# A change to a kernel

A Trainium2 kernel in raw Bass. Each change is traced through the code before it is run; then its result is given, and at the end why.

## The inputs

The reference program's inputs, by name, type and shape:

~~~text
x: float32 [32, 128, 128]
ctx_1024: float32 [32, 128, 128]
L0_xattn_Wq: float32 [128, 128]
L0_xattn_bq: float32 [128]
L0_xattn_Wk: float32 [128, 128]
L0_xattn_bk: float32 [128]
L0_xattn_Wv: float32 [128, 128]
L0_xattn_bv: float32 [128]
L0_xattn_Wo: float32 [128, 128]
L0_xattn_bo: float32 [128]
L0_ffn_conf_w: float32 [8, 128]
L0_ffn_conf_b: float32 [8]
L0_ffn_gate_w: float32 [8, 512, 128]
L0_ffn_up_w: float32 [8, 512, 128]
L0_ffn_down_w: float32 [8, 128, 512]
L0_ffn_wealth: float32 [8]
~~~

## The kernel

This version passes the check below. Parts that the changes do not touch are left out, as marked.

~~~python
from contextlib import ExitStack
import concourse.bass as bass
from concourse import mybir
ALU = mybir.AluOpType
ACT = mybir.ActivationFunctionType
AX_X = mybir.AxisListType.X
F32 = mybir.dt.float32
F16 = mybir.dt.float16
BF16 = mybir.dt.bfloat16
U32 = mybir.dt.uint32
# ... lines 11 to 17 stand in the diff
    E, _, I3 = w_pack.shape
    I = I3 // 3
    H, HD = 16, D // 16
    UB = 4
    UNITS = NB // UB
    UT = UB * L
# ... lines 24 to 30 stand in the diff
    NT = NB * L
    TB = 2
    TT = TB * P
    REGION = NT + TT
    ROW = D + 2
    TILES = (NT * TOP + E * (TT - 1)) // TT
# ... lines 37 to 39 left out
    with ExitStack() as ctx:
        def sb(name, shape, dt=F32):
            return ctx.enter_context(nc.sbuf_tensor(name, shape, dt))
        def sem(name):
            return ctx.enter_context(nc.semaphore(name))
        ident = sb("ident", [P, P])
# ... lines 46 to 52 stand in the diff
        eps = sb("eps", [P, UB])
        carrier = sb("carrier", [P, 5])
        iota8 = sb("iota8", [P, E])
        qk_s = sb("qk_s", [P, 2 * P + 2])
        Wk_s, Wq_s, bk_c, bq_c = qk_s[:, 0:P], qk_s[:, P:2 * P], qk_s[:, 2 * P:2 * P + 1], qk_s[:, 2 * P + 1:2 * P + 2]
        vo_s = sb("vo_s", [P, 4 * P + 3 * E])
        Wv_s, Wo_s, bv_b, bo_b = (vo_s[:, k * P:(k + 1) * P] for k in range(4))
        confT, cb_b, wealth_b = (vo_s[:, 4 * P + k * E:4 * P + (k + 1) * E] for k in range(3))
        bq_neg, bk_neg = sb("bq_neg", [P, 1]), sb("bk_neg", [P, 1])
        bq_one, bk_one = sb("bq_one", [P, 1]), sb("bk_one", [P, 1])
        x_all = sb("x_all", [P, NB, P])
        cT = [sb(f"cT{i}", [P, NCH, 2, CH]) for i in range(2)]
# ... lines 65 to 69 left out
        shift1 = sb("shift1", [P, UB])
        xhat = sb("xhat", [P, UB, P])
        xT = sb("xT", [P, UT])
# ... lines 73 to 88 stand in the diff
        ve2 = sb("ve2", [P, UB])
        nm2 = sb("nm2", [P, UB])
# ... lines 91 to 93 left out
        x2T = sb("x2T", [P, UT])
        conf = sb("conf", [P, UB, E])
        conf_e = sb("conf_e", [P, UB, E])
# ... lines 97 to 105 left out
        before = sb("before", [P, E], BF16)
        earlier = sb("earlier", [P, P], BF16)
# ... lines 108 to 140 left out
        xg_halves = xg[:].rearrange("p k s r -> p (k s r)").bitcast(F16).rearrange("p (k s r) -> p k s r", k=4, s=TB)
        xgT = sb("xgT", [P, 2, 2, TT], F16)
        y_to = sb("y_to", [P, 4, TB], U32)
        y_scale = sb("y_scale", [P, 4, TB])
        silu = sb("silu", [P, 2, HC * TT])
# ... lines 146 to 159 stand in the diff
        const_dve = sem("const_dve")
        x_loaded = [sem(f"x_loaded{i}") for i in range(2)]
# ... lines 162 to 164 left out
        mv1_done = sem("mv1_done")
        ve1_done = sem("ve1_done")
# ... lines 167 to 173 stand in the diff
        k_ps = sem("k_ps")
        v_ps = sem("v_ps")
# ... lines 176 to 194 stand in the diff
        ao_ps = sem("ao_ps")
        x1_done = sem("x1_done")
# ... lines 197 to 208 left out
        lg_ps = sem("lg_ps")
        lg_done = sem("lg_done")
        lg_exp = sem("lg_exp")
# ... lines 212 to 219 left out
        rows_to_done = sem("rows_to_done")
# ... lines 221 to 240 left out
        y_loaded = [sem(f"y_loaded{i}") for i in range(UNITS)]
        sum_done = sem("sum_done")
        out_done = sem("out_done")
        stored = sem("stored")
# ... lines 245 to 251 stand in the diff
                body(i * 2 + 1, 1)
                body(i * 2 + 2, 0)
            body(UNITS - 1, (UNITS - 1) % 2)
        def tiles(engine, step, ahead=0):
# ... lines 256 to 266 left out
        def first(u):
            return isinstance(u, int) and u == 0
        def last(u):
            return isinstance(u, int) and u == UNITS - 1
        @block.sync
        def _(sp):
# ... lines 273 to 297 left out
            for e in range(E):
                at = sp.value_load(pad_at[0:1, e:e + 1], min_val=e * REGION, max_val=e * REGION + NT)
# ... lines 300 to 302 left out
            def load_tile(i, k):
                at = sp.value_load(row_at[0:1, bass.ds(i, 1)], min_val=0, max_val=E * REGION)
# ... lines 305 to 315 left out
            for u in range(UNITS):
                sp.wait_ge(out_done, u + 1)
                sp.dma_start(out_tok[:, bass.ds(u * UB, UB), :], x_all[:, bass.ds(u * UB, UB), :]).then_inc(stored, 16)
            sp.wait_ge(stored, 16 * UNITS)
        @block.gpsimd
        def _(pool):
            n_made = [0]
            def made(ins):
                ins.then_inc(const_made, 1)
                n_made[0] += 1
                pool.wait_ge(const_made, n_made[0])
            def rstd(mv_done, mv, ve, nm, ve_done, rs, rs_done, shift, shift_done, u):
                pool.wait_ge(mv_done, UB * (u + 1))
                pool.tensor_tensor(nm[:], zero[:], mv[:, :, 0], ALU.subtract).then_inc(ve_done, 1)
                pool.tensor_tensor(ve[:], mv[:, :, 1], eps[:], ALU.add).then_inc(ve_done, 1)
                pool.wait_ge(ve_done, 2 * u + 2)
                pool.tensor_tensor(rs[:], ve[:], minus_half[:], ALU.pow).then_inc(rs_done, 1)
                pool.wait_ge(rs_done, u + 1)
# ... lines 334 to 350 stand in the diff
                pool.wait_ge(row_hi_done, u + 1)
                for s in range(TOP):
                    pool.tensor_tensor(row_halves[:, :, s, D:2 * D], x2hat[par][:], row_halves[:, :, s, 0:D], ALU.subtract).then_inc(row_lo_done, 1)
                if not first(u):
                    pool.wait_ge(id_next, u)
                pool.tensor_tensor(token_rows[:, :, :, D + 1], pair_id[:], unit_start[:], ALU.add).then_inc(row_id_done, 1)
            def dispatch(u, batches):
                if 0 in batches:
                    pool.wait_ge(row_lo_done, TOP * (u + 1))
                    pool.wait_ge(weights_done, TOP * (u + 1))
                    pool.wait_ge(rows_to_done, u + 1)
                    pool.wait_ge(row_id_done, u + 1)
                    pool.tensor_tensor(unit_start[:], unit_start[:], unit_ids[:], ALU.add).then_inc(id_next, 1)
                for b in batches:
                    for s in range(TOP):
                        pool.indirect_dma_start(by_expert, bass.IndirectOffsetOnAxis(ap=rows_to[:, s, b:b + 1], axis=0),
                                                token_rows[:, b, s, :], None).then_inc(dispatched, 16)
            def body(u, par):
                if not last(u):
                    front(u + 1)
                if not first(u):
# ... lines 372 to 384 stand in the diff
            made(pool.affine_select(ident[:], ones[:], [[1, P]], ALU.is_equal, 0.0, base=0, channel_multiplier=-1))
            made(pool.memset(minus_half[:], -0.5))
# ... lines 387 to 402 stand in the diff
            made(pool.affine_select(earlier[:], ones_b[:], [[1, P]], ALU.is_gt, 0.0, base=0, channel_multiplier=-1))
            made(pool.iota(region[:], [[REGION, E]], base=0, channel_multiplier=0, allow_small_or_imprecise_dtypes=True))
            made(pool.iota(pair_id[:], [[TOP * L, UB], [1, TOP]], base=0, channel_multiplier=TOP, allow_small_or_imprecise_dtypes=True))
            made(pool.iota(tile_no[:], [[1, SLOTS]], base=0, channel_multiplier=0, allow_small_or_imprecise_dtypes=True))
            made(pool.memset(before[:], 0.0))
            made(pool.memset(unit_ids[:], float(TOP * UT)))
# ... lines 409 to 418 stand in the diff
                body(i * 2, 0)
                body(i * 2 + 1, 1)
            body(UNITS - 2, 0)
            body(UNITS - 1, 1)
            dispatch(UNITS - 2, range(UB // 2))
# ... lines 424 to 427 left out
            def tile_step(i, k):
                if at_least(i, 1):
                    pool.wait_ge(y_done, TB * i)
                if before_end(i):
# ... lines 432 to 434 left out
                    pool.tensor_tensor(y_scale[:, k, :], xg[:, k, :, D], ones[:, 0:TB], ALU.mult).then_inc(y_to_done, 1)
# ... lines 436 to 444 left out
        def _(act):
            def weights(u, par, m):
                act.wait_ge(w_loaded[par], 16 * (u // 2) + 16)
                act.activation(w_hi[:, bass.ds(u * (3 * I) + m * I, I)], w_raw[par][:, m, :], ACT.Copy, scale=WSCALE).then_inc(whi_done, 1)
            def norm(dst, u, rs, shift, done):
                for b in range(UB):
                    act.activation(dst[:, b, :], x_all[:, bass.ds(u * UB + b, 1), :].rearrange("p o d -> p (o d)"),
                                   ACT.Identity, bias=shift[:, b:b + 1], scale=rs[:, b:b + 1]).then_inc(done, 1)
            def front_norm(u):
                act.wait_ge(shift1_done, u + 1)
                if not first(u):
                    act.wait_ge(xT_ps, u)
                norm(xhat, u, rstd1, shift1, xhat_done)
            def tail_norm(u, par):
                act.wait_ge(shift2_done, u + 1)
                norm(x2hat[par], u, rstd2, shift2, x2hat_done)
            def front_copy_x(u):
                act.wait_ge(xT_ps, u + 1)
                act.activation(xT[:], bank[0][:], ACT.Copy).then_inc(xT_copied, 1)
            def front_exp(u, m):
                ps, ready, bneg = ((bank[1], k_ps, bk_neg), (bank[0], q_ps, bq_neg))[m]
                act.wait_ge(ready, u + 1)
# ... lines 467 to 492 stand in the diff
            def tail_rows(u, par):
                act.wait_ge(x2hat_done, UB * (u + 1))
                if not first(u):
# ... lines 496 to 529 stand in the diff
                    tail_rows(u - 1, 1 - par)
            front_norm(0)
            front_copy_x(0)
# ... lines 533 to 544 stand in the diff
            tail_exp1(UNITS - 1)
            tail_rows(UNITS - 1, (UNITS - 1) % 2)
            tail_exp2(UNITS - 1)
            def results(i, kk):
# ... lines 549 to 552 left out
                for s in range(TB):
                    act.activation(y_sb[:, kk, s, :], bank[6 + kk % 2][:, s * P:(s + 1) * P], ACT.Copy,
                                   scale=y_scale[:, kk, s:s + 1]).then_inc(y_done, 1)
            def tile_step(i, k):
                if before_end(i):
                    for q in range(2):
# ... lines 559 to 561 left out
                        act.activation(silu[:, q, :], bank[q][:], ACT.Silu, scale=1.0 / WSCALE).then_inc(silu_done, 1)
# ... lines 563 to 575 left out
        def _(dve):
# ... lines 577 to 600 left out
            def elu_k(u, par):
                dve.wait_ge(exp_done, 2 * u + 1)
                dve.scalar_tensor_tensor(kT[:], bank[1][:], bk_one[:], expn[:, 0, :], ALU.add, ALU.max).then_inc(qk_done, 1)
# ... lines 604 to 632 stand in the diff
                for b in range(UB):
                    cols = slice(b * L, (b + 1) * L)
# ... lines 635 to 667 stand in the diff
                    ins.then_inc(router, 1)
                    step[0] = step[0] + 1
                    if wait:
                        dve.wait_ge(router, step[0])
                dve.wait_ge(lg_exp, u + 1)
# ... lines 673 to 679 left out
                dve.tensor_tensor(vdiff[:], top[:, :, 1], top[:, :, 0], ALU.subtract).then_inc(vdiff_done, 1)
                for b in range(UB):
                    done(dve.max_index(topi[:, b, :], top[:, b, :], bids[:, b, :]), wait=(b == UB - 1))
                for s in range(TOP):
                    done(dve.tensor_tensor(hot[:, s], iota8[:].unsqueeze(1).to_broadcast([P, UB, E]),
                                           topi[:, :, s:s + 1].to_broadcast([P, UB, E]), ALU.is_equal), wait=(s == 1))
                done(dve.tensor_tensor(chosen[:], hot[:, 0], hot[:, 1], ALU.add))
            def tail_weights(u):
# ... lines 688 to 697 left out
                dve.tensor_scalar(token_rows[:, :, 0, D], wts[:], 1.0 / WSCALE, None, ALU.mult).then_inc(weights_done, 1)
                dve.scalar_tensor_tensor(token_rows[:, :, 1, D], wts[:], 1.0 / WSCALE, vexp[:], ALU.mult, ALU.mult).then_inc(weights_done, 1)
            def tail_place(u):
                dve.wait_ge(rank_ps, u + 1)
                dve.tensor_tensor(rank[:], bank[7][:, 64:64 + UB * E].rearrange("p (b e) -> p b e", b=UB),
                                  region[:].unsqueeze(1).to_broadcast([P, UB, E]), ALU.add).then_inc(placing, 1)
                dve.tensor_reduce(chosen_sum[:], chosen[:].rearrange("p b e -> p e b"), AX_X, ALU.add).then_inc(placing, 1)
                dve.wait_ge(placing, 3 * u + 2)
                dve.tensor_tensor(place[:], hot[:], rank[:].unsqueeze(1).to_broadcast([P, TOP, UB, E]), ALU.mult).then_inc(placing, 1)
                dve.tensor_tensor(before[:], before[:], chosen_sum[:], ALU.add).then_inc(before_done, 1)
                dve.wait_ge(placing, 3 * u + 3)
                with nc.allow_low_precision(reason="a row's number is a whole number, exact in any of the types"):
                    dve.tensor_reduce(rows_to[:], place[:], AX_X, ALU.add).then_inc(rows_to_done, 1)
            def weights(u, par, m):
                dve.wait_ge(whi_done, 3 * u + m + 1)
                cols = bass.ds(u * (3 * I) + m * I, I)
                dve.scalar_tensor_tensor(w_lo[:, cols], w_raw[par][:, m, :], WSCALE, w_hi[:, cols], ALU.mult, ALU.subtract).then_inc(wlo_done, 1)
            def body(u, par):
                if not first(u):
# ... lines 717 to 758 stand in the diff
            for b_c, b_n, b_1 in ((bk_c, bk_neg, bk_one), (bq_c, bq_neg, bq_one)):
                dve.tensor_scalar(b_n[:], b_c, -1.0, None, ALU.mult).then_inc(const_dve, 1)
                dve.tensor_scalar(b_1[:], b_c, 1.0, None, ALU.add).then_inc(const_dve, 1)
            for i in range(2):
                dve.memset(Vexp[i][:], 0.0)
            dve.wait_ge(const_made, N_MADE)
            dve.tensor_reduce(headmask[:], headsel[:].rearrange("p r j -> p j r"), AX_X, ALU.add).then_inc(const_dve, 1)
# ... lines 766 to 782 stand in the diff
            n_table = [0]
            def entry(ins):
                ins.then_inc(table, 1)
# ... lines 786 to 789 left out
            dve.tensor_tensor(pad_at[:], count[:], region[0:1, :], ALU.add).then_inc(pad_at_done, 1)
# ... lines 791 to 836 left out
            for u in range(UNITS):
                dve.wait_ge(y_loaded[u], 16)
                xu = x_all[:, u * UB:(u + 1) * UB, :]
                dve.tensor_tensor(xu, xu, y_back[u % 2][:, u // 2, :, 0, :], ALU.add).then_inc(sum_done, 1)
                dve.wait_ge(sum_done, u + 1)
                dve.tensor_tensor(xu, xu, y_back[u % 2][:, u // 2, :, 1, :], ALU.add).then_inc(out_done, 1)
        @block.tensor
        def _(pe):
# ... lines 845 to 924 stand in the diff
                for b in range(UB):
                    ins = pe.transpose(bank[7][:, b * L:(b + 1) * L], x2hat[par][:, b, :], ident[:])
# ... lines 927 to 934 stand in the diff
                if not first(u):
                    pe.wait_ge(before_done, u)
                ps = bank[7][:, 64:64 + UB * E]
                pe.matmul(ps, earlier[:], chosen[:].rearrange("p b e -> p (b e)"), start=True, stop=False, skip_group_check=True)
                for b in range(UB - 1):
                    pe.matmul(ps[:, (b + 1) * E:].rearrange("p (n e) -> p n e", e=E), ones_b[:],
                              chosen[:, b:b + 1, :].to_broadcast([P, UB - 1 - b, E]), start=False, stop=False, skip_group_check=True)
                pe.matmul(ps.rearrange("p (b e) -> p b e", b=UB), ones_b[:], before[:].unsqueeze(1).to_broadcast([P, UB, E]),
                          start=False, stop=True, skip_group_check=True).then_inc(rank_ps, 1)
# ... lines 944 to 983 stand in the diff
            front_transpose_x(0)
# ... lines 985 to 995 stand in the diff
            tail_x2(UNITS - 1, (UNITS - 1) % 2)
            tail_logits(UNITS - 1)
            tail_rank(UNITS - 1)
            pe.wait_ge(before_done, UNITS)
            pe.matmul(bank[7][:, 96:96 + E], ones_b[:], before[:], start=True, stop=True).then_inc(count_ps, 1)
            def transposes(i, k):
# ... lines 1002 to 1004 left out
                for half in range(2):
                    for s in range(TB):
                        at = half * TB + s
                        ins = pe.transpose(bank[4 + k % 2][:, at * (P // 2):(at + 1) * (P // 2)].bitcast(F16),
                                           xg_halves[:, k % 4, s, half * P:(half + 1) * P], ident_h[:])
                ins.then_inc(xgT_ps, 1)
            def gate_up(i, k, col):
                pe.wait_ge(xgT_copied, i + 1)
                x_hi, x_lo = xgT[:, k % 2, 0, :], xgT[:, k % 2, 1, :]
                for q in range(2):
                    if at_least(i, 1):
                        pe.wait_ge(hid_done, 2 * i + q - 1)
                    for m, ready in ((0, gate_ps), (1, up_ps)):
                        for c in range(HC):
                            ps = bank[2 * m + q][:, c * TT:(c + 1) * TT]
# ... lines 1020 to 1022 left out
                            ins = pe.matmul(ps, w_lo[:, w], x_hi, start=False, stop=True, skip_group_check=True)
                        ins.then_inc(ready, 1)
            def down(i, k, col):
# ... lines 1026 to 1028 left out
                for c in range(IC):
                    w = bass.ds(col + (2 * I + c * P), P)
                    for s in range(TB):
                        ps = bank[6 + k % 2][:, s * P:(s + 1) * P]
# ... lines 1033 to 1035 left out
                        ins = pe.matmul(ps, hid_lo[:, k % 2, q, h], w_hi[:, w], start=False, stop=(c == IC - 1), skip_group_check=True)
# ... lines 1037 to 1066 left out
def kernel(**inputs):
# ... lines 1068 to 1073 left out
    half = length // 2
    def rows(name):
# ... lines 1076 to 1098 left out
~~~

## The check

Each version is built for the chip and then run in the instruction-level simulator with its race detector on. The run must end, and the outputs must be finite and agree with the reference within bounds. A version can fail by a data race, a semaphore race, a deadlock, NaN or inf, wrong values, a read of memory that it has not written, or a refusal by the build. The simulator fills memory that was never written with NaN and refuses most reads of bytes that still belong to an earlier tile.

## Change 1, to the kernel above

~~~diff
--- before.py
+++ after.py
@@ -11,7 +11,6 @@
 I32 = mybir.dt.int32
 P = 128
 WSCALE = 64.0
-KSCALE = 16.0
 EPS = 1e-5
 def attention_moe_kernel(nc, x_tok, ctx_dup, qk_pack, vo_pack, w_pack, out_tok):
     L, NB, D = x_tok.shape
@@ -24,7 +23,8 @@
     CH = 64
     NCH = UB * L // CH
     RG = 4
-    NBLK = 2 * RG
+    RJ = 2 * RG
+    SPAN = L + CH
     IC = I // P
     HC = IC // 2
     TOP = 2
@@ -46,7 +46,6 @@
         causal = sb("causal", [P, CH])
         headmask = sb("headmask", [P, 4])
         headsel = sb("headsel", [P, RG, 4])
-        blockdiag = sb("blockdiag", [P, P])
         ones = sb("ones", [P, P])
         minus_half = sb("minus_half", [P, UB])
         zero = sb("zero", [P, UB])
@@ -73,16 +72,10 @@
         expn = sb("expn", [P, 2, UT])
         qT = [sb(f"qT{i}", [P, UT]) for i in range(2)]
         kT = sb("kT", [P, UT])
-        q_hi, q_lo = ([sb(f"{n}{i}", [P, UT], F16) for i in range(2)] for n in ("q_hi", "q_lo"))
-        k_hi, k_lo = (sb(n, [P, UT], F16) for n in ("k_hi", "k_lo"))
-        k_scaled, q_scaled = (sb(n, [P, UT]) for n in ("k_scaled", "q_scaled"))
-        Khi, Klo = ([sb(f"{n}{i}", [P, NCH, 4, CH], F16) for i in range(2)] for n in ("Khi", "Klo"))
-        Vexp = [sb(f"Vexp{i}", [P, NCH, RG, 2, 32]) for i in range(2)]
-        Vtok = sb("Vtok", [CH, UB, P])
-        Ktok = sb("Ktok", [CH, UB, P])
-        state = [sb(f"state{i}", [P, UB, P]) for i in range(2)]
+        Kexp = [sb(f"Kexp{i}", [P, NCH, 4, CH]) for i in range(2)]
+        Vexp = [sb(f"Vexp{i}", [P, NCH, RJ, 32]) for i in range(2)]
         Z = sb("Z", [P, UT])
-        Pm = sb("Pm", [P, 4, UT])
+        Pm = sb("Pm", [P, 2, RJ, SPAN])
         oT = sb("oT", [P, UT])
         stats2 = sb("stats2", [P, UB, 6])
         mv2 = sb("mv2", [P, UB, 2])
@@ -146,14 +139,18 @@
         silu_warm = sb("silu_warm", [P, 1])
         hid = sb("hid", [P, 2, HC * TT])
         hid_hi = sb("hid_hi", [P, 2, 2, HC * TT], F16)
-        hid_lo = Klo[0][:].rearrange("p c j s -> p (c j s)").rearrange("p (k q t) -> p k q t", k=2, q=2)
+        hid_lo = Kexp[0][:].rearrange("p c j s -> p (c j s)").bitcast(F16)[:, 0:4 * HC * TT].rearrange("p (k q t) -> p k q t", k=2, q=2)
         y_sb = sb("y_sb", [P, 4, TB, P])
         BACK = UNITS // 2 * UB * TOP * P
         y_back = [w[:, 0:2 * BACK].bitcast(F32).rearrange("p (u b s d) -> p u b s d", u=UNITS // 2, b=UB, s=TOP)
                   for w in (w_hi, w_lo)]
         by_expert = nc.dram_tensor("by_expert", (E * REGION + TT, ROW), F32, kind="Internal").ap()
         by_token = nc.dram_tensor("by_token", (NT * TOP, D), F32, kind="Internal").ap()
-        bank = [ctx.enter_context(nc.psum_tensor(f"bank{i}", [P, 512], F32)) for i in range(8)]
+        low_banks = [ctx.enter_context(nc.psum_tensor(f"bank{i}", [P, 512], F32)) for i in range(2)]
+        scores4 = ctx.enter_context(nc.psum_tensor("scores4", [P, RG, 512], F32))
+        high_banks = [ctx.enter_context(nc.psum_tensor(f"bank{i}", [P, 512], F32)) for i in range(6, 8)]
+        bank = [b[:] for b in low_banks] + [scores4[:, r, :] for r in range(RG)] + [b[:] for b in high_banks]
+        score_groups = scores4[:, :, 0:2 * SPAN].rearrange("p r (j t) -> p r j t", j=2)
         qk_loaded = sem("qk_loaded")
         const_loaded = sem("const_loaded")
         const_made = sem("const_made")
@@ -167,7 +164,6 @@
         rstd1_done = sem("rstd1_done")
         shift1_done = sem("shift1_done")
         xhat_done = sem("xhat_done")
-        xb_done = sem("xb_done")
         xT_ps = sem("xT_ps")
         xT_copied = sem("xT_copied")
         q_ps = sem("q_ps")
@@ -176,19 +172,12 @@
         neg_done = sem("neg_done")
         exp_done = sem("exp_done")
         qk_done = sem("qk_done")
-        qkhi_done = sem("qkhi_done")
-        kmask_hi_done = sem("kmask_hi_done")
-        kmask_lo_done = sem("kmask_lo_done")
-        qkscaled_done = sem("qkscaled_done")
-        qklo_done = sem("qklo_done")
+        kexp_done = sem("kexp_done")
         vexp_done = sem("vexp_done")
-        ktok_ps = sem("ktok_ps")
-        ktok_copied = sem("ktok_copied")
-        state_ps = sem("state_ps")
-        state_done = sem("state_done")
         z_done = sem("z_done")
         scores_ps = sem("scores_ps")
-        p_done = sem("p_done")
+        diag_done = sem("diag_done")
+        off_done = sem("off_done")
         av_done = sem("av_done")
         o_done = sem("o_done")
         rz_done = sem("rz_done")
@@ -245,7 +234,7 @@
         block = ctx.enter_context(nc.Block())
         TABLE = 19
         ROWS_AT = 13
-        N_MADE = 24
+        N_MADE = 22
         def units(engine, body):
             body(0, 0)
             with engine.Fori(0, (UNITS - 2) // 2) as i:
@@ -334,17 +323,6 @@
                 pool.tensor_tensor(shift[:], nm[:], rs[:], ALU.mult).then_inc(shift_done, 1)
             def front(u):
                 rstd(mv1_done, mv1, ve1, nm1, ve1_done, rstd1, rstd1_done, shift1, shift1_done, u)
-            def front_low(u, par, m):
-                dst, src, hi = ((k_lo, k_scaled, k_hi), (q_lo[par], q_scaled, q_hi[par]))[m]
-                if m == 0 and not first(u):
-                    pool.wait_ge(kmask_lo_done, 4 * u)
-                pool.wait_ge(qkscaled_done, 2 * u + m + 1)
-                pool.wait_ge(qkhi_done, 2 * u + m + 1)
-                pool.tensor_tensor(dst[:], src[:], hi[:], ALU.subtract).then_inc(qklo_done, 1)
-            def front_bias(u):
-                pool.wait_ge(xhat_done, UB * (u + 1))
-                xu = x_all[:, bass.ds(u * UB, UB), :]
-                pool.tensor_tensor(xu, xu, bo_b.unsqueeze(1).to_broadcast([P, UB, P]), ALU.add).then_inc(xb_done, 1)
             def tail(u):
                 rstd(mv2_done, mv2, ve2, nm2, ve2_done, rstd2, rstd2_done, shift2, shift2_done, u)
             def tail_rows(u, par):
@@ -372,13 +350,8 @@
                     tail(u - 1)
                 if not (isinstance(u, int) and u < 2):
                     dispatch(u - 2, range(UB // 2))
-                if not last(u):
-                    front_low(u + 1, 1 - par, 0)
                 if not (isinstance(u, int) and u < 2):
                     dispatch(u - 2, range(UB // 2, UB))
-                if not last(u):
-                    front_low(u + 1, 1 - par, 1)
-                    front_bias(u + 1)
                 if not first(u):
                     tail_rows(u - 1, 1 - par)
             made(pool.memset(ones[:], 1.0))
@@ -387,16 +360,13 @@
             made(pool.memset(eps[:], EPS))
             made(pool.memset(zero[:], 0.0))
             front(0)
-            made(pool.memset(causal[:], 1.0 / (KSCALE * KSCALE)))
+            made(pool.memset(causal[:], 1.0))
             for half in range(2):
                 rows = slice(half * CH, half * CH + CH)
                 made(pool.affine_select(causal[rows, :], causal[rows, :], [[1, CH]], ALU.is_ge, 0.0, base=0, channel_multiplier=-1))
             ones_h = ones[:, 0:H].rearrange("p (r j) -> p r j", r=RG)
             made(pool.affine_select(headsel[:], ones_h, [[-4 * HD, RG], [-HD, 4]], ALU.is_ge, 0.0, base=0, channel_multiplier=1))
             made(pool.affine_select(headsel[:], headsel[:], [[4 * HD, RG], [HD, 4]], ALU.is_ge, 0.0, base=HD - 1, channel_multiplier=-1))
-            bd = blockdiag[:].rearrange("p (h k) -> p h k", h=H)
-            made(pool.affine_select(bd, ones[:].rearrange("p (h k) -> p h k", h=H), [[-HD, H], [0, HD]], ALU.is_ge, 0.0, base=0, channel_multiplier=1))
-            made(pool.affine_select(bd, bd, [[HD, H], [0, HD]], ALU.is_ge, 0.0, base=HD - 1, channel_multiplier=-1))
             made(pool.iota(iota8[:], [[1, E]], base=0, channel_multiplier=0, allow_small_or_imprecise_dtypes=True))
             made(pool.tensor_copy(ident_h[:], ident[:]))
             made(pool.memset(ones_b[:], 1.0))
@@ -409,10 +379,6 @@
             made(pool.memset(unit_start[:], 0.0))
             made(pool.memset(pad_row[:], 0.0))
             made(pool.memset(pad_row[:, D + 1:D + 2], FAR))
-            pool.wait_ge(const_loaded, 16)
-            front_bias(0)
-            front_low(0, 0, 0)
-            front_low(0, 0, 1)
             body(0, 0)
             body(1, 1)
             with pool.Fori(1, UNITS // 2 - 1) as i:
@@ -467,26 +433,19 @@
                 act.activation(expn[:, m, :], ps[:], ACT.Relu, bias=bneg[:], scale=-1.0).then_inc(neg_done, 1)
                 act.wait_ge(neg_done, 2 * u + m + 1)
                 act.activation(expn[:, m, :], expn[:, m, :], ACT.Exp, scale=-1.0).then_inc(exp_done, 1)
-            def front_high(u, par, m):
-                dst, src = ((k_hi, kT), (q_hi[par], qT[par]))[m]
-                act.wait_ge(qk_done, 2 * u + m + 1)
-                if m == 0 and not first(u):
-                    act.wait_ge(qklo_done, 2 * u - 1)
-                act.activation(dst[:], src[:], ACT.Copy, scale=KSCALE).then_inc(qkhi_done, 1)
-            def front_scale(u, par, m):
-                dst, src = ((k_scaled, kT), (q_scaled, qT[par]))[m]
-                act.wait_ge(qk_done, 2 * u + m + 1)
-                if not first(u):
-                    act.wait_ge(qklo_done, 2 * u + m - 1)
-                act.activation(dst[:], src[:], ACT.Copy, scale=KSCALE).then_inc(qkscaled_done, 1)
-            def front_keys_high(u, par):
-                act.wait_ge(qkhi_done, 2 * u + 1)
+            def front_keys(u, par):
+                act.wait_ge(qk_done, 2 * u + 1)
+                if not (isinstance(u, int) and u < 2):
+                    act.wait_ge(scores_ps, UB * (u - 1))
                 for j in range(4):
-                    act.activation(Khi[par][:, :, j, :], k_hi[:].rearrange("p (c s) -> p c s", s=CH), ACT.Copy,
-                                   scale=headmask[:, j:j + 1]).then_inc(kmask_hi_done, 1)
-            def front_ktok(u):
-                act.wait_ge(ktok_ps, u + 1)
-                act.activation(Ktok[:].rearrange("p b d -> p (b d)"), bank[0][0:CH, :], ACT.Copy).then_inc(ktok_copied, 1)
+                    act.activation(Kexp[par][:, :, j, :], kT[:].rearrange("p (c s) -> p c s", s=CH), ACT.Copy,
+                                   scale=headmask[:, j:j + 1]).then_inc(kexp_done, 1)
+            def off_scores(u, b):
+                act.wait_ge(scores_ps, UB * u + b + 1)
+                if b >= 2 or not first(u):
+                    act.wait_ge(av_done, UB * u + b - 1)
+                act.activation(Pm[:, b % 2, :, CH:L].rearrange("p (r j) t -> p r j t", r=RG),
+                               score_groups[:, :, :, CH:L], ACT.Copy).then_inc(off_done, 1)
             def tail_x2(u, par):
                 act.wait_ge(x2T_ps, u + 1)
                 act.activation(x2T[:], bank[7][:], ACT.Copy).then_inc(x2T_copied, 1)
@@ -496,34 +455,33 @@
                     act.wait_ge(dispatched, 16 * UB * TOP * u)
                 act.activation(row_halves[:, :, :, 0:D], x2hat[par][:].unsqueeze(2).to_broadcast([P, UB, TOP, D]), ACT.Copy).then_inc(row_hi_done, 1)
             def tail_exp1(u):
-                act.wait_ge(lg_done, u + 1)
-                act.activation(conf_e[:], conf[:], ACT.Exp, scale=-1.0).then_inc(lg_exp, 1)
+                act.wait_ge(lg_ps, u + 1)
+                act.activation(conf_e[:], bank[7][:, 0:UB * E].rearrange("p (b e) -> p b e", b=UB), ACT.Exp, scale=-1.0).then_inc(lg_exp, 1)
             def tail_exp2(u):
                 act.wait_ge(vdiff_done, u + 1)
                 act.activation(vexp[:], vdiff[:], ACT.Exp).then_inc(vexp_act, 1)
             def body(u, par):
+                off_scores(u, 0)
                 weights(u, par, 0)
+                if not last(u):
+                    front_norm(u + 1)
+                off_scores(u, 1)
+                if not last(u):
+                    front_exp(u + 1, 0)
+                    front_copy_x(u + 1)
+                if not first(u):
+                    tail_norm(u - 1, 1 - par)
+                off_scores(u, 2)
+                if not last(u):
+                    front_exp(u + 1, 1)
+                if not first(u):
+                    tail_x2(u - 1, 1 - par)
+                if not last(u):
+                    front_keys(u + 1, 1 - par)
+                off_scores(u, 3)
+                if not first(u):
+                    tail_exp1(u - 1)
                 weights(u, par, 1)
-                if not last(u):
-                    front_norm(u + 1)
-                    front_copy_x(u + 1)
-                if not first(u):
-                    tail_norm(u - 1, 1 - par)
-                if not last(u):
-                    front_exp(u + 1, 0)
-                    front_exp(u + 1, 1)
-                if not first(u):
-                    tail_x2(u - 1, 1 - par)
-                if not last(u):
-                    front_scale(u + 1, 1 - par, 0)
-                    front_high(u + 1, 1 - par, 0)
-                    front_scale(u + 1, 1 - par, 1)
-                    front_ktok(u + 1)
-                    front_high(u + 1, 1 - par, 1)
-                if not first(u):
-                    tail_exp1(u - 1)
-                if not last(u):
-                    front_keys_high(u + 1, 1 - par)
                 weights(u, par, 2)
                 if not first(u):
                     tail_exp2(u - 1)
@@ -533,12 +491,7 @@
             act.wait_ge(const_dve, 5)
             front_exp(0, 0)
             front_exp(0, 1)
-            front_high(0, 0, 0)
-            front_scale(0, 0, 0)
-            front_high(0, 0, 1)
-            front_scale(0, 0, 1)
-            front_keys_high(0, 0)
-            front_ktok(0)
+            front_keys(0, 0)
             units(act, body)
             tail_norm(UNITS - 1, (UNITS - 1) % 2)
             tail_x2(UNITS - 1, (UNITS - 1) % 2)
@@ -604,29 +557,16 @@
             def elu_q(u, par):
                 dve.wait_ge(exp_done, 2 * u + 2)
                 dve.scalar_tensor_tensor(qT[par][:], bank[0][:], bq_one[:], expn[:, 1, :], ALU.add, ALU.max).then_inc(qk_done, 1)
-            def front_keys_low(u, par):
-                dve.wait_ge(qklo_done, 2 * u + 1)
-                for j in range(4):
-                    dve.tensor_scalar(Klo[par][:, :, j, :], k_lo[:].rearrange("p (c s) -> p c s", s=CH),
-                                      headmask[:, j:j + 1], None, ALU.mult).then_inc(kmask_lo_done, 1)
             def front_v(u, par):
                 dve.wait_ge(v_ps, u + 1)
                 for half in range(2):
-                    ps = bank[2 + half]
                     for a in range(2):
                         rows = slice(a * CH, a * CH + CH)
                         cs = slice(half * NCH // 2, (half + 1) * NCH // 2)
-                        src = ps[rows, :].rearrange("p (x j a k) -> p x j a k", j=2, a=2, k=HD)[:, :, :, a, :]
-                        dst = Vexp[par][rows, cs].rearrange("p c r j (i a k) -> p (c r) j i a k", i=2, a=2)
-                        for j in range(2):
-                            bvv = bv_b[rows, :].rearrange("p (r j a k) -> p r j a k", r=RG, j=2, a=2)[:, :, j, a, :]
-                            dve.tensor_tensor(
-                                dst[:, :, j, j, a, :].rearrange("p (c r) k -> p c r k", r=RG),
-                                src[:, :, j, :].rearrange("p (c r) k -> p c r k", r=RG),
-                                bvv.unsqueeze(1).to_broadcast([CH, NCH // 2, RG, HD]), ALU.add).then_inc(vexp_done, 1)
-                    dve.tensor_tensor(Vtok[:, 2 * half:2 * half + 2, :],
-                                      ps[0:CH, :].rearrange("p (b c k) -> p b c k", b=2, c=2)[:, :, 0, :],
-                                      bv_b[0:CH, :].unsqueeze(1).to_broadcast([CH, 2, P]), ALU.add).then_inc(vexp_done, 1)
+                        src = bank[half][rows, :].rearrange("p (c g a k) -> p c g a k", g=RJ, a=2, k=HD)[:, :, :, a, :]
+                        dst = Vexp[par][rows, cs, :, a * HD:(a + 1) * HD]
+                        bvv = bv_b[rows, :].rearrange("p (g a k) -> p g a k", g=RJ, a=2)[:, :, a, :]
+                        dve.tensor_tensor(dst, src, bvv.unsqueeze(1).to_broadcast([CH, NCH // 2, RJ, HD]), ALU.add).then_inc(vexp_done, 1)
             def front_z(u, par):
                 if not first(u):
                     dve.wait_ge(o_done, u)
@@ -635,33 +575,23 @@
                     dve.tensor_tensor_scan(Z[:, cols], ones[:], qT[par][:, cols], 0.0, ALU.mult, ALU.add).then_inc(z_done, 1)
                 dve.wait_ge(z_done, UB * (u + 1))
                 dve.reciprocal(Z[:], Z[:]).then_inc(rz_done, 1)
-            def front_state(u, par):
-                dve.wait_ge(state_ps, u + 1)
-                dve.tensor_tensor(state[par][:], bank[1][:].rearrange("p (b k) -> p b k", b=UB),
-                                  blockdiag[:].unsqueeze(1).to_broadcast([P, UB, P]), ALU.mult).then_inc(state_done, 1)
-            def mask_scores(u, t):
-                dve.wait_ge(scores_ps, NBLK * u + t + 1)
-                if t >= 4:
-                    dve.wait_ge(av_done, NBLK * u + t - 3)
-                elif not first(u):
-                    dve.wait_ge(av_done, NBLK * u + t - 3)
-                dve.tensor_tensor(Pm[:, t % 4, :].rearrange("p (n t) -> p n t", t=CH),
-                                  bank[4 + t % 2][:].rearrange("p (n t) -> p n t", t=CH),
-                                  causal[:].unsqueeze(1).to_broadcast([P, UT // CH, CH]), ALU.mult).then_inc(p_done, 1)
+            def mask_scores(u, b):
+                dve.wait_ge(off_done, UB * u + b + 1)
+                if b >= 2 or not first(u):
+                    dve.wait_ge(av_done, UB * u + b - 1)
+                for at in (0, L):
+                    dve.tensor_tensor(Pm[:, b % 2, :, at:at + CH].rearrange("p (r j) t -> p r j t", r=RG),
+                                      score_groups[:, :, :, at:at + CH],
+                                      causal[:].unsqueeze(1).unsqueeze(1).to_broadcast([P, RG, 2, CH]), ALU.mult).then_inc(diag_done, 1)
             def tail_o(u, par):
-                dve.wait_ge(av_done, NBLK * (u + 1))
+                dve.wait_ge(av_done, UB * (u + 1))
                 dve.wait_ge(rz_done, u + 1)
                 dve.tensor_tensor(oT[:], bank[6][:], Z[:], ALU.mult).then_inc(o_done, 1)
             def tail_x1(u):
                 dve.wait_ge(ao_ps, u + 1)
-                dve.wait_ge(xb_done, u + 1)
                 xu = x_all[:, bass.ds(u * UB, UB), :]
                 dve.tensor_tensor(xu, bank[7][:].rearrange("p (b d) -> p b d", b=UB), xu, ALU.add).then_inc(x1_done, 1)
             ROUTER = 12
-            def tail_bids(u):
-                dve.wait_ge(lg_ps, u + 1)
-                lg = bank[7][:, 0:UB * E].rearrange("p (b e) -> p b e", b=UB)
-                dve.tensor_tensor(conf[:], lg, cb_b.unsqueeze(1).to_broadcast([P, UB, E]), ALU.add).then_inc(lg_done, 1)
             def tail_choose(u):
                 step = [ROUTER * u]
                 def done(ins, wait=True):
@@ -717,42 +647,30 @@
                     tail_o(u - 1, 1 - par)
                 if not last(u):
                     front_stats(u + 1, 1 - par)
-                mask_scores(u, 1)
-                if not last(u):
                     front_aggregate(u + 1)
-                weights(u, par, 0)
+                mask_scores(u, 0)
                 if not first(u):
                     tail_x1(u - 1)
                     tail_stats(u - 1)
-                weights(u, par, 1)
+                mask_scores(u, 1)
                 if not first(u):
                     tail_aggregate(u - 1)
+                front_z(u, par)
+                if not last(u):
+                    elu_k(u + 1, 1 - par)
                 mask_scores(u, 2)
-                front_z(u, par)
-                mask_scores(u, 3)
-                if not last(u):
-                    elu_k(u + 1, 1 - par)
-                mask_scores(u, 4)
+                weights(u, par, 0)
                 if not last(u):
                     elu_q(u + 1, 1 - par)
                     front_v(u + 1, 1 - par)
-                mask_scores(u, 5)
-                if not first(u):
-                    tail_bids(u - 1)
-                if not last(u):
-                    front_keys_low(u + 1, 1 - par)
                 if not first(u):
                     tail_choose(u - 1)
-                mask_scores(u, 6)
-                mask_scores(u, 7)
-                if not last(u):
-                    front_state(u + 1, 1 - par)
+                mask_scores(u, 3)
+                weights(u, par, 1)
                 weights(u, par, 2)
                 if not first(u):
                     tail_weights(u - 1)
                     tail_place(u - 1)
-                if not last(u):
-                    mask_scores(u + 1, 0)
             front_stats(0, 0)
             front_aggregate(0)
             dve.wait_ge(qk_loaded, 16)
@@ -766,17 +684,13 @@
             dve.wait_ge(const_dve, 5)
             elu_k(0, 0)
             elu_q(0, 0)
-            front_keys_low(0, 0)
             dve.wait_ge(const_loaded, 16)
             front_v(0, 0)
-            mask_scores(0, 0)
-            front_state(0, 0)
             units(dve, body)
             tail_o(UNITS - 1, (UNITS - 1) % 2)
             tail_x1(UNITS - 1)
             tail_stats(UNITS - 1)
             tail_aggregate(UNITS - 1)
-            tail_bids(UNITS - 1)
             tail_choose(UNITS - 1)
             tail_weights(UNITS - 1)
             tail_place(UNITS - 1)
@@ -845,80 +759,61 @@
             def front_transpose_x(u):
                 pe.wait_ge(xhat_done, UB * (u + 1))
                 if not first(u):
-                    pe.wait_ge(ktok_copied, u)
+                    pe.wait_ge(vexp_done, 4 * u - 2)
                 for b in range(UB):
                     ins = pe.transpose(bank[0][:, b * L:(b + 1) * L], xhat[:, b, :], ident[:])
                 ins.then_inc(xT_ps, 1)
             def front_project_k(u, par):
                 pe.wait_ge(ctx_loaded[par], 16 * (u // 2) + 16)
                 if not first(u):
-                    pe.wait_ge(state_done, u)
-                pe.matmul(bank[1][:], Wk_s, cT[par][:, :, 0, :], start=True, stop=True).then_inc(k_ps, 1)
+                    pe.wait_ge(vexp_done, 4 * u)
+                pe.matmul(bank[1], Wk_s, cT[par][:, :, 0, :], start=True, stop=True).then_inc(k_ps, 1)
             def front_project_q(u):
                 pe.wait_ge(xT_copied, u + 1)
-                pe.matmul(bank[0][:], Wq_s, xT[:], start=True, stop=True).then_inc(q_ps, 1)
+                pe.matmul(bank[0], Wq_s, xT[:], start=True, stop=True).then_inc(q_ps, 1)
             def front_values(u, par):
-                if not first(u):
-                    pe.wait_ge(vexp_done, 10 * u)
+                pe.wait_ge(qk_done, 2 * (u + 1))
                 for c in range(NCH):
-                    ins = pe.matmul(bank[2 + c // 4][:, (c % 4) * P:(c % 4 + 1) * P], cT[par][:, c, :, :], Wv_s, start=True, stop=True)
+                    ins = pe.matmul(bank[c // 4][:, (c % 4) * P:(c % 4 + 1) * P], cT[par][:, c, :, :], Wv_s, start=True, stop=True)
                 ins.then_inc(v_ps, 1)
-            def front_ktok(u):
-                pe.wait_ge(qk_done, 2 * u + 2)
-                for b in range(UB):
-                    ins = pe.transpose(bank[0][:, b * P:(b + 1) * P], kT[:, b * L:(b + 1) * L], ident[:])
-                ins.then_inc(ktok_ps, 1)
-            def front_state(u):
-                pe.wait_ge(ktok_copied, u + 1)
-                pe.wait_ge(vexp_done, 10 * (u + 1))
-                for b in range(UB):
-                    ins = pe.matmul(bank[1][:, b * P:(b + 1) * P], Ktok[:, b, :], Vtok[:, b, :], start=True, stop=True)
-                ins.then_inc(state_ps, 1)
-            def scores(u, par, t):
-                bb, r = t // RG, t % RG
-                rows = slice(32 * r, 32 * r + 32)
-                if t == 0:
-                    pe.wait_ge(kmask_hi_done, 4 * (u + 1))
-                    pe.wait_ge(kmask_lo_done, 4 * (u + 1))
-                    pe.wait_ge(qklo_done, 2 * (u + 1))
-                if t >= 2:
-                    pe.wait_ge(p_done, NBLK * u + t - 1)
-                elif not first(u):
-                    pe.wait_ge(p_done, NBLK * u + t - 1)
-                for n in range(4):
-                    c = bb * 4 + n
-                    q_h, q_l = q_hi[par][rows, c * CH:(c + 1) * CH], q_lo[par][rows, c * CH:(c + 1) * CH]
-                    for j in range(2):
-                        ps = bank[4 + t % 2][:, (n * 2 + j) * CH:(n * 2 + j + 1) * CH]
-                        k_h, k_l = Khi[par][rows, c, 2 * j:2 * j + 2, :], Klo[par][rows, c, 2 * j:2 * j + 2, :]
-                        pe.matmul(ps, k_h, q_h, start=(n == 0 and j == 0), stop=False, skip_group_check=True)
-                        pe.matmul(ps, k_h, q_l, start=False, stop=False, skip_group_check=True)
-                        ins = pe.matmul(ps, k_l, q_h, start=False, stop=True, skip_group_check=True)
+            def scores(u, par, b):
+                if b == 0:
+                    pe.wait_ge(kexp_done, 4 * (u + 1))
+                    pe.wait_ge(qk_done, 2 * (u + 1))
+                if b >= 1 or not first(u):
+                    pe.wait_ge(diag_done, 2 * (UB * u + b))
+                for j in range(2):
+                    for h in range(2):
+                        c = 2 * b + h
+                        at, n = (0, L) if h == 0 else (L, CH)
+                        for r in range(RG):
+                            rows = slice(32 * r, 32 * r + 32)
+                            ins = pe.matmul(scores4[:, r, j * SPAN + at:j * SPAN + at + n], Kexp[par][rows, c, 2 * j:2 * j + 2, :],
+                                            qT[par][rows, c * CH:c * CH + n], start=(j == 0 and h == 0), stop=True, skip_group_check=True)
                 ins.then_inc(scores_ps, 1)
-            def values(u, par, t):
-                bb, r = t // RG, t % RG
-                rows = slice(32 * r, 32 * r + 32)
-                if t == 0:
-                    pe.wait_ge(state_done, u + 1)
+            def values(u, par, b):
+                if b == 0:
+                    pe.wait_ge(vexp_done, 4 * (u + 1))
                     if not first(u):
                         pe.wait_ge(o_done, u)
-                    for b in range(UB):
-                        pe.matmul(bank[6][:, b * L + CH:(b + 1) * L], state[par][:, b, :], qT[par][:, b * L + CH:(b + 1) * L],
-                                  start=(b == 0), stop=False, skip_group_check=True)
-                pe.wait_ge(p_done, NBLK * u + t + 1)
-                for n in range(4):
-                    c = bb * 4 + n
+                pe.wait_ge(diag_done, 2 * (UB * u + b + 1))
+                for h in range(2):
+                    c = 2 * b + h
+                    at, n = (0, L) if h == 0 else (L, CH)
                     for j in range(2):
-                        ins = pe.matmul(bank[6][rows, c * CH:(c + 1) * CH], Vexp[par][:, c, r, j, :],
-                                        Pm[:, t % 4, (n * 2 + j) * CH:(n * 2 + j + 1) * CH],
-                                        start=False, stop=(j == 1), skip_group_check=True)
+                        for r in range(RG):
+                            ins = pe.matmul(bank[6][32 * r:32 * r + 32, c * CH:c * CH + n], Vexp[par][:, c, 2 * r:2 * r + 2, :].rearrange("p g k -> p (g k)")[:, 16 * j:16 * j + 32],
+                                            Pm[:, b % 2, 2 * r + j, at:at + n],
+                                            start=(b == 0 and h == 0 and j == 0), stop=(h == 1 and j == 1), skip_group_check=True)
                 ins.then_inc(av_done, 1)
             def tail_out(u):
+                if not first(u):
+                    pe.wait_ge(rows_to_done, u)
+                pe.matmul(bank[7].rearrange("p (b d) -> p b d", b=UB), ones[0:1, :], bo_b[0:1, :].unsqueeze(1).to_broadcast([1, UB, P]),
+                          start=True, stop=False, skip_group_check=True)
                 pe.wait_ge(o_done, u + 1)
-                if not first(u):
-                    pe.wait_ge(rows_to_done, u)
                 for b in range(UB):
-                    ins = pe.matmul(bank[7][:, b * P:(b + 1) * P], oT[:, b * L:(b + 1) * L], Wo_s, start=True, stop=True)
+                    ins = pe.matmul(bank[7][:, b * P:(b + 1) * P], oT[:, b * L:(b + 1) * L], Wo_s, start=False, stop=True, skip_group_check=True)
                 ins.then_inc(ao_ps, 1)
             def tail_x2(u, par):
                 pe.wait_ge(x2hat_done, UB * (u + 1))
@@ -927,8 +822,10 @@
                 ins.then_inc(x2T_ps, 1)
             def tail_logits(u):
                 pe.wait_ge(x2T_copied, u + 1)
+                pe.matmul(bank[7][:, 0:UB * E].rearrange("p (b e) -> p b e", b=UB), ones[0:1, :], cb_b[0:1, :].unsqueeze(1).to_broadcast([1, UB, E]),
+                          start=True, stop=False, skip_group_check=True)
                 for b in range(UB):
-                    ins = pe.matmul(bank[7][:, b * E:(b + 1) * E], x2T[:, b * L:(b + 1) * L], confT, start=True, stop=True)
+                    ins = pe.matmul(bank[7][:, b * E:(b + 1) * E], x2T[:, b * L:(b + 1) * L], confT, start=False, stop=True, skip_group_check=True)
                 ins.then_inc(lg_ps, 1)
             def tail_rank(u):
                 pe.wait_ge(router, 12 * u + 10)
@@ -944,40 +841,28 @@
             def body(u, par):
                 if not first(u):
                     tail_out(u - 1)
+                scores(u, par, 1)
+                values(u, par, 0)
+                if not last(u):
+                    front_project_k(u + 1, 1 - par)
+                    front_transpose_x(u + 1)
                 scores(u, par, 2)
-                values(u, par, 0)
-                if not last(u):
-                    front_transpose_x(u + 1)
+                if not last(u):
+                    front_project_q(u + 1)
+                values(u, par, 1)
+                if not first(u):
+                    tail_x2(u - 1, 1 - par)
+                if not last(u):
+                    front_values(u + 1, 1 - par)
                 scores(u, par, 3)
-                if not last(u):
-                    front_project_k(u + 1, 1 - par)
-                    front_project_q(u + 1)
-                scores(u, par, 4)
-                if not first(u):
-                    tail_x2(u - 1, 1 - par)
-                if not last(u):
-                    front_values(u + 1, 1 - par)
-                values(u, par, 1)
+                if not first(u):
+                    tail_logits(u - 1)
                 values(u, par, 2)
                 if not first(u):
-                    tail_logits(u - 1)
-                if not last(u):
-                    front_ktok(u + 1)
-                scores(u, par, 5)
+                    tail_rank(u - 1)
                 values(u, par, 3)
-                scores(u, par, 6)
-                values(u, par, 4)
-                scores(u, par, 7)
-                if not last(u):
-                    front_state(u + 1)
+                if not last(u):
                     scores(u + 1, 1 - par, 0)
-                if not first(u):
-                    tail_rank(u - 1)
-                values(u, par, 5)
-                if not last(u):
-                    scores(u + 1, 1 - par, 1)
-                values(u, par, 6)
-                values(u, par, 7)
             pe.wait_ge(qk_loaded, 16)
             front_project_k(0, 0)
             pe.wait_ge(const_made, 2)
@@ -985,11 +870,8 @@
             front_project_q(0)
             pe.wait_ge(const_loaded, 16)
             front_values(0, 0)
-            front_ktok(0)
             pe.wait_ge(const_made, N_MADE)
             scores(0, 0, 0)
-            scores(0, 0, 1)
-            front_state(0)
             pe.wait_ge(const_dve, 5)
             units(pe, body)
             tail_out(UNITS - 1)
~~~

### Trace

1. Hunks in order.
   - `KSCALE` goes; `NBLK` becomes `RJ = 8`; `SPAN = 192`. `blockdiag` goes.
   - Split F16 q/k, `Vtok`, `Ktok` and `state` go. `Kexp` [P,8,4,64] F32 x2, `Vexp` [P,8,8,32] and `Pm` [P,2,8,192] arrive.
   - `hid_lo` aliases `Kexp[0]`. PSUM: banks 0-1, `scores4` (banks 2-5), banks 6-7; `bank` entries become APs.
   - Semaphores: `kexp_done`, `diag_done`, `off_done` are new; eleven go. `N_MADE` 24 to 22.
   - Pool loses `front_low`, `front_bias` and its `const_loaded` wait.
   - ACT gains `front_keys` and `off_scores`; `tail_exp1` reads bank 7.
   - DVE: new `front_v` and `mask_scores`; `tail_bids`, `front_state`, `front_keys_low` go.
   - PE: new waits on banks 0/1, new `scores` and `values`, one-row bias matmuls. All bodies are reordered.

2. Sizes and aliases. `Kexp` is 8·4·64·4 = 8192 B each, 16384 B in all, where the four Khi/Klo buffers took 4·4096 B, also 16384. `Pm` grows from 8192 to 12288 B, but far more is removed, so space shrinks. The old `Klo` view held 2048 F16, so 4·HC·TT = 2048; the new slice takes 2048 of 4096. PSUM is 2+4+2 banks = 8. A score block ends at column 384 ≤ 512, inside one bank.

3. `N_MADE`: two `made(...)` calls on `bd` are gone, 24−2 = 22. `const_dve` still gets 4 bias operations plus `headmask` = 5.

4. Is the score layout right? `c = 2*b+h`. For h=0, keys of chunk 2b meet 128 queries at columns 0:128; for h=1, keys of chunk 2b+1 meet 64 queries at 128:192. The mask covers `at` 0 and 128, 64 wide each; `off_scores` copies 64:128, where every key precedes every query. All 192 columns of `Pm` are written exactly once. `causal` is now 1.0, matching the missing 16x on each factor.

5. Does the overlapping `Vexp` window pick the right heads? Entry g=2r+j holds head a=0 in columns 0:8 and a=1 in 8:16; 16:32 stay zero from the memset. Window 16j:16j+32 over 64 columns: j=0 gives values then 16 zeros; j=1 gives columns 16:48, 16 zeros and then pair 1. Outputs are rows 0:16 and 16:32 of the quadrant. `Kexp` places head 2j on partitions 0:63 and head 2j+1 on 64:127, matching `rows` for a=0 and a=1.

6. Written bits. In `scores`, `start` is true at j=0,h=0 for each r, and r has its own bank; the later three regions find clear bits and overwrite. Row tiles write different banks, so the row-tile collision of the Trainium skill's PSUM page does not arise. In `values`, bank 6 is cleared once per quadrant at b=0,h=0,j=0 and each r writes its own 32 partitions. Column 128b+64 gets h0j0 overwrite, then three adds; column 128b gets h0j0 and h0j1. In `tail_out` and `tail_logits` the K=1 matmul clears and seeds through the PE, and the b matmuls add. `ones[0:1]` and `bo_b[0:1]` both start at partition 0, and `ones` and `vo_s` are loaded by PE's earlier waits.

7. Can ACT, DVE and PE meet in banks 2-5? ACT waits `scores_ps` G+1, DVE waits `off_done` G+1, PE's next scores wait `diag_done` 2·G. First: G=0 has no wait; `scores(0,0,1)` waits 2. At u=1, b=0 it waits 8, all four groups of unit 0. The three engines strictly alternate.

8. `Pm` slot reuse. At G=2 slot 0 needs values 0: the wait is `av_done` 1. At u=1, b=0 (G=4) it is 3, so values 2 are complete. `values` waits `diag_done` 2(G+1), which covers ACT's write through DVE's `off_done` wait.

9. Banks 0/1. `front_v` increments 4 times per unit, half 0 first. `front_transpose_x(1)` waits 2 (bank 0 read); `front_project_k(1)` waits 4 (bank 1 read). `front_values` waits `qk_done` 2(u+1), after both elu reads, themselves after ACT's exps.

10. Removed waits on Pool. `front_bias` waited for `xhat_done`, which also kept `rstd1`/`shift1` from being overwritten while ACT reads them. Does something else hold? `front(u+1)` waits `mv1_done` from DVE body(u), after `tail_o(u-1)` with `av_done` 4u; PE's last values come after `front_transpose_x(u)`, which waited `xhat_done`. For u=0, DVE passed `exp_done` in `elu_k(0)`, after ACT's `front_norm(0)`. PE matmuls complete in program order and ACT is strict FIFO, so the chain stands.

11. `Kexp[par]` rewrite at u=2 waits `scores_ps` 4, every score of unit 0. `kT` rewrite waits `exp_done`, which ACT raises after the previous `front_keys`. `expn`: ACT's next exp waits `k_ps`, which needs `vexp_done`, past both elus. `front_z(u)` reads `qT` after `mask_scores(u,0)`, whose scores waited `qk_done` 2(u+1).

12. Bank 7. ACT now reads logits. `tail_rank` waits `router` 12u+10, raised by DVE only after `lg_exp`; no overlap with ACT. `tail_out(u)` waits `rows_to_done` u, after the rank read. Lines 673-679 are left out; whether they name `conf` is not printed.

13. Deadlock at a middle unit. S1 waits mask0, ACT norm frees the transpose, S2 waits mask1, ACT copy frees Q. ACT `tail_norm` waits DVE `tail_aggregate`, after mask1, which off1 already fed. `front_values` needs elu_q, which needs exp1 after off2; S2 is earlier on PE. `tail_choose` needs logits, which PE issues after S3, released by mask2. Mask3 stands behind `tail_choose`, while ACT's off3 needs only S3 and `av_done` of values 1. `tail_rank` precedes V3 and needs `tail_choose` only. First trip: S0 is in the prologue. Last trip: the `not last(u)` parts drop out. No cycle.

14. Operand rules. New DVE and ACT operands have three free dims, one tensor from PSUM per DVE instruction; Pool touches no PSUM. The Trainium skill allows one instruction to read several PSUM banks.

15. Weighing. Most suspicions closed on a printed line. The riskiest new access is ACT and DVE reading the single-buffered `scores4` between PE writes, closed by `pe.wait_ge(diag_done, 2 * (UB * u + b))` together with DVE's `off_done` wait. The residue is the hidden router lines. The forecast is a pass.

Verdict before the run: it passes the check (chance of passing: 87 in 100).

### Result

The version passed the check. It also gave the right result on a Trainium2 chip.

## Why change 1 passed

A near version failed with a data race:

~~~text
PsumBankConflict: PSUM bank conflict (core 0): DVE READ(scores4) and the earlier Activation READ(scores4) both use PSUM bank 2, partitions 0-31, and nothing orders them: the earlier instruction is Activation instruction #14 and engine DVE is only synchronized with Activation instructions through #13.
Prior Instruction I-1079 : ACT Activation wait:S[scores_ps]>=1 out=[dt.float32@Pm_set+64:[[3072, 128], [192, 8], [1, 64]]] in=[dt.float32@scores4_set+64:[[2048, 128], [512, 4], [192, 2], [1, 64]], 0, 1, 0] func=ActivationFunctionType.Copy  update:S[off_done]++1
[cut]
~~~

From that version to this one:

~~~diff
--- before.py
+++ after.py
@@ -577,5 +577,5 @@
                 dve.reciprocal(Z[:], Z[:]).then_inc(rz_done, 1)
             def mask_scores(u, b):
-                dve.wait_ge(scores_ps, UB * u + b + 1)
+                dve.wait_ge(off_done, UB * u + b + 1)
                 if b >= 2 or not first(u):
                     dve.wait_ge(av_done, UB * u + b - 1)
@@ -783,5 +783,4 @@
                 if b >= 1 or not first(u):
                     pe.wait_ge(diag_done, 2 * (UB * u + b))
-                    pe.wait_ge(off_done, UB * u + b)
                 for j in range(2):
                     for h in range(2):
@@ -799,5 +798,4 @@
                         pe.wait_ge(o_done, u)
                 pe.wait_ge(diag_done, 2 * (UB * u + b + 1))
-                pe.wait_ge(off_done, UB * u + b + 1)
                 for h in range(2):
                     c = 2 * b + h
~~~

Likeliest place to break: ACT and DVE both read `scores4`. `off_scores` reads columns 64:128 of each 192-column group, `mask_scores` reads 0:64 and 128:192; both touch banks 2 to 5 over all partitions. Disjoint columns do not help. The Trainium skill's PSUM page states that two engines on one bank and 32-partition quadrant collide, two reads included; the message applies that rule.

In the near version `mask_scores` waited with `dve.wait_ge(scores_ps, UB * u + b + 1)`, the semaphore on which `off_scores` also waits. PE's increment released both. The message names Activation instruction #14, which waits for `scores_ps` at 1, and a DVE read of bank 2, with DVE synchronized only through #13.

Now the line is `dve.wait_ge(off_done, UB * u + b + 1)`. ACT raises `off_done` when its copy completes, so DVE reads afterwards. DVE then adds 2 to `diag_done`, and PE rewrites the banks only after `pe.wait_ge(diag_done, 2 * (UB * u + b))`. For group 1 that value is 2, for group 4 it is 8. The order PE, ACT, DVE, PE is closed for every group. The wait in `values`, for `diag_done` at `2 * (UB * u + b + 1)`, also covers ACT's write of `Pm`.

The version also gave the right result on the chip.

The trace in hindsight. The forecast was right. Step 7 decided it: `scores_ps`, `off_done` and `diag_done` make three engines alternate, with waits of 2 for group 1 and 8 for group 4, both of which recount correctly. Step 15 named the same access and closing line.

Step 13 is false in "needs `tail_choose` only": `tail_rank` also has `pe.wait_ge(before_done, u)` when not first. That value comes from the `tail_place` of the unit before, issued one DVE body earlier, so no cycle follows. Step 14 is too wide in "have three free dims": the operands of `front_keys` and the logits read in `tail_exp1` have two, so at most three is what holds. Step 1 is too wide in "All bodies are reordered": the Pool body only loses calls. Neither slip changes the forecast.

Step 12 left open whether lines 673-679 name `conf`; the pass settles that the router runs correctly, not what those lines say. Steps 8 to 11 recount as written.

To carry over. When the read of a PSUM tile is split between ACT and DVE, check that one engine's read waits for the other's completion and not only for PE's, because disjoint columns of one bank and quadrant still collide.
